# Regrouping of the pick accumulators in PSUM: group size, number of rotating buffers, and the PE and DVE schedules that follow from them

A Trainium2 kernel in raw Bass, reviewed for correctness before it was run.

## The reference

~~~python
import numpy as np
import jax
import jax.numpy as jnp
def _softmax(x, axis=-1):
    return jax.nn.softmax(x, axis=axis)
def _gelu(x):
    return jax.nn.gelu(x, approximate=True)
def _silu(x):
    return jax.nn.silu(x)
def _sigmoid(x):
    return jax.nn.sigmoid(x)
def _layernorm(x, axis=-1, eps=1e-05):
    m = jnp.mean(x, axis=axis, keepdims=True)
    v = jnp.var(x, axis=axis, keepdims=True)
    return (x - m) / jnp.sqrt(v + eps)
def _scatter_add(tgt, idx, src, axis=0):
    return tgt.at[idx].add(src)
def _segment_sum(src, seg, n):
    return jax.ops.segment_sum(src, seg, n)
kernel_name = 'mk_adj_resnorm_d1_adj_r2_5afd79'
def setup_inputs(seed: int=0):
    np.random.seed(seed)
    _w = jnp.asarray
    def _rec_inputs():
        import jax
        import jax.numpy as jnp
        _gk = jax.random.key(seed)
        x = -0.0005146 + 1 * jax.random.normal(jax.random.fold_in(_gk, 1), (8, 1024, 128), jnp.float32)
        _w = (1.0 + jnp.arange(1024, dtype=jnp.float32)) ** (-0.5)
        _w = _w / _w.mean()
        _pij = jnp.clip(0.0078125 * _w[:, None] * _w[None, :], 0.0, 1.0)
        _a = jax.random.uniform(jax.random.fold_in(_gk, 2), (8, 1024, 1024)) < _pij
        adj = _a.astype(jnp.int32)
        return (x, adj)
    x, adj = _rec_inputs()
    def _L0_gnn_setup():
        import jax, jax.numpy as jnp
        import numpy as np
        B, N, C, OUT, S = (4, 1024, 128, 128, 25)
        DENSITY = 0.008
        key = jax.random.key(seed)
        kA, kX, kW = jax.random.split(key, 3)
        A = jax.random.bernoulli(kA, DENSITY, (B, N, N)).astype(jnp.int32)
        X = jax.random.normal(kX, (B, N, C), dtype=jnp.float32)
        W = jax.random.normal(kW, (2 * C, OUT), dtype=jnp.float32) * np.float32(1.0 / np.sqrt(2 * C))
        b = jnp.zeros((OUT,), dtype=jnp.float32)
        return {'A': A, 'X': X, 'W': W, 'b': b}
    _L0_gnn_all = _L0_gnn_setup()
    _L0_gnn_in = {k: v for k, v in _L0_gnn_all.items() if k in ('W', 'b')}
    del _L0_gnn_all
    return {'x': x, 'adj': adj, 'L0_gnn_W': _L0_gnn_in['W'], 'L0_gnn_b': _L0_gnn_in['b']}
def reference(x, adj, L0_gnn_W, L0_gnn_b):
    import jax
    import jax.numpy as jnp
    def _L0_gnn_ref(A, X, W, b):
        import jax, jax.numpy as jnp
        import numpy as np
        B, N, C, OUT, S = (4, 1024, 128, 128, 25)
        DENSITY = 0.008
        mask = A != 0
        neg_inf = jnp.float32(-jnp.inf)
        pri = -jnp.arange(N, dtype=jnp.float32)
        scores = jnp.where(mask, pri, neg_inf)
        vals, idx = jax.lax.top_k(scores, S)
        valid = vals > neg_inf
        feats = jax.vmap(lambda x, i: x[i])(X, idx)
        feats = jnp.where(valid[..., None], feats, neg_inf)
        agg = feats.max(axis=2)
        degree = mask.sum(axis=-1)
        agg = jnp.where((degree <= S)[..., None], jnp.maximum(agg, 0.0), agg)
        h = jnp.concatenate([X, agg], axis=-1)
        out = jax.nn.relu(jnp.einsum('bnf,fo->bno', h, W) + b)
        return out
    x = _layernorm(x + _L0_gnn_ref(adj, x, L0_gnn_W, L0_gnn_b), axis=-1)
    return x
_drawn_inputs = setup_inputs
def setup_inputs(seed=0):
    import zlib
    import numpy as np
    out = dict(_drawn_inputs(seed))
    spreads = {'L0_gnn_b': (0.0, 0.1)}
    factors = {}
    for name, (base, spread) in spreads.items():
        noise = np.random.default_rng([zlib.crc32(name.encode()), seed]).standard_normal(out[name].shape)
        drawn = base * np.exp(spread * noise) if base else spread * noise
        out[name] = jnp.asarray(drawn.astype(out[name].dtype))
    for name, factor in factors.items():
        out[name] = (out[name] * factor).astype(out[name].dtype)
    return out
~~~

## The kernel before

This version passed the check below.

Parts that the change does not touch are left out, as marked.

~~~python
import concourse.bass as bass
from concourse import mybir
from contextlib import ExitStack
F32 = mybir.dt.float32
BF16 = mybir.dt.bfloat16
I32 = mybir.dt.int32
U32 = mybir.dt.uint32
ALU = mybir.AluOpType
ACT = mybir.ActivationFunctionType
AX = mybir.AxisListType
P = 128
K = 25
EPS = 1e-5
BIG = 3.0e38
MARK = 256
RANKS8 = 8
ROUNDS = -(-(K + 1) // RANKS8)
LAST_STEP = 2 * ROUNDS
BANK = 4
PARTS = 3
BANKS = 3
BUFFERS = 2
FRONT = 7
DEPTHS = {1: (12, 7, 6, 6, 6, 5, 5, 5),
          2: (9, 6, 5, 5, 5, 5, 5, 4), 3: (9, 6, 5, 5, 5, 5, 5, 4),
          4: (7, 5, 4, 4, 4, 4, 4, 4), 5: (7, 5, 4, 4, 4, 4, 4, 4),
          6: (7, 5, 4, 4, 4, 4, 4, 4), 7: (7, 5, 4, 4, 4, 4, 4, 4)}
DEEPER = 2
TURNS = {1: 0, 3: 1}
LOW = 6
HIGH_BLOCKS = 2
ACT_RANKS = 2
SHARED = {1: (((0, 11), (3, 5), (4, 6), (5, 5), (7, 5)), ((0, 12), (1, 7), (3, 6), (4, 5), (6, 5))),
          2: (((0, 9), (1, 5), (2, 5), (3, 5), (4, 5), (6, 5)), ((1, 6), (5, 5), (6, 4), (7, 4))),
          4: (((0, 7), (1, 5), (2, 4), (4, 4), (5, 4), (6, 4), (7, 4)), ((3, 4), (5, 3)), ((6, 3), (7, 3)))}
SHARED.update({3: SHARED[2], 5: SHARED[4], 6: SHARED[4], 7: SHARED[4]})
SHARES = max(len(shared) for shared in SHARED.values())
def banks(depths, shared):
    taken = {member for slot in shared for member in slot}
    own = [next(r for r in range(d + 1) if r == d or (kb, r + 1) in taken) for kb, d in enumerate(depths)]
    assert sum(own) + len(taken) == sum(depths)
    runs = [((kb, r, min(BANK, d - r)),) for kb, d in enumerate(own) for r in range(0, d, BANK)]
    runs.sort(key=lambda run: -run[0][2])
    filled = []
    for run in runs + [tuple((kb, r - 1, 1) for kb, r in slot) for slot in shared]:
        n = run[0][2]
        for bank in filled:
            used = max(piece[3] + piece[2] for piece in bank)
            if used + n <= BANK:
                break
        else:
            bank, used = [], 0
            filled.append(bank)
        for kb, r, n in run:
            for a, z in ((r, min(r + n, LOW)), (max(r, LOW), r + n)):
                if a < z:
                    bank.append((kb, a, z - a, used + a - r))
    return filled
def groups(depths, shared):
    filled = banks(depths, shared)
    filled.sort(key=lambda bank: max(r + n for kb, r, n, place in bank))
    count = -(-len(filled) // BANKS)
    first = [len(filled) * g // count for g in range(count + 1)]
    return [[(kb, r, n, BANK * h + place) for h, bank in enumerate(filled[first[g]:first[g + 1]])
             for kb, r, n, place in bank] for g in range(count)]
def build(nc, x, adj, W, b, out):
    B, N, C = x.shape
    NT = N // P
    MT = NT - 1
    MAIN = B * MT
    EXTRA = NT * DEEPER // (2 * BANK)
    LEVELS = 2
    VIOLS = NT + 1 + SHARES
    GROUPS = {s: groups(DEPTHS[s], SHARED[s]) for s in range(1, NT)}
    COUNT = {s: len(GROUPS[s]) for s in range(1, NT)}
    FIRST = {s: sum(COUNT[t] for t in range(1, s)) for s in range(1, NT)}
    BATCH_GROUPS = sum(COUNT.values())
    MAX_GROUPS = max(COUNT.values())
    HOTS = {s: DEPTHS[s][0] - ACT_RANKS for s in DEPTHS}
    RANKS = max(d[0] for d in DEPTHS.values())
    assert FRONT == MT
    SLOTS = {s: [max(n + place for kb, r, n, place in group) for group in GROUPS[s]] for s in GROUPS}
    assert all({place + k for kb, r, n, place in group for k in range(n)} == set(range(SLOTS[s][p]))
               for s in GROUPS for p, group in enumerate(GROUPS[s]))
    assert all(sum(piece[2] for group in GROUPS[s] for piece in group) == sum(DEPTHS[s]) for s in GROUPS)
    assert all(d[HIGH_BLOCKS] <= LOW and list(d) == sorted(d, reverse=True) for d in DEPTHS.values())
    KINDS = [[t for t in DEPTHS if DEPTHS[t] == d] for d in sorted(set(DEPTHS.values()), reverse=True)]
    def runs(depths):
        starts = [kb for kb in range(NT) if kb == 0 or depths[kb] != depths[kb - 1]]
        return list(zip(starts, starts[1:] + [NT]))
    ALIKE = [(min(alike), max(alike)) for alike in ([t for t in SHARED if SHARED[t] == SHARED[a]] for a in (1, 2, 4))]
    REACHES = 1 + sum(len(slot) for a, z in ALIKE for slot in SHARED[a])
    TABLES = 8 + sum(len(runs(DEPTHS[kind[0]])) for kind in KINDS)
    x_rows = x.rearrange("b n c -> (b n) c")
    x_tiles = x.rearrange("b (t p) c -> b p t c", p=P)
    out_tiles = out.rearrange("b (t p) c -> b p t c", p=P)
    adj_tiles = adj.rearrange("b (t p) n -> (b t) p n", p=P)
    ctx = ExitStack()
    with ctx:
        def sb(name, shape, dt):
            return ctx.enter_context(nc.sbuf_tensor(name, shape, dt))
        def psum(name, shape, dt):
            return ctx.enter_context(nc.psum_tensor(name, shape, dt))
        def sem(name):
            return ctx.enter_context(nc.semaphore(name))
        w_sb = sb("w_sb", [P, 2, C], F32)
        bias = sb("bias", [PARTS, C], F32)
        bias_rest = sb("bias_rest", [PARTS, C], F32)
        bias_part = sb("bias_part", [PARTS, PARTS, C], BF16)
        bias_row = sb("bias_row", [PARTS, PARTS, C], F32)
        bias_two = sb("bias_two", [PARTS, C], F32)
        bias_bf = sb("bias_bf", [PARTS, C], BF16)
        ones_row = sb("ones_row", [PARTS, P], BF16)
        ones_bf = sb("ones_bf", [P, 1], BF16)
        eps = sb("eps", [P, 1], F32)
        first_bias = sb("first_bias", [P, 1], F32)
        second_bias = sb("second_bias", [P, 1], F32)
        one = sb("one", [P, 1], F32)
        falling = sb("falling", [P, N], F32)
        row_base = sb("row_base", [P, B], F32)
        iota_work = sb("iota_work", [P, P], F32)
        ident = sb("ident", [P, P], F32)
        ident_bf = sb("ident_bf", [P, P], BF16)
        rank_of = sb("rank_of", [P, P], F32)
        rank_bf = sb("rank_bf", [P, P], BF16)
        depth_tab = sb("depth_tab", [P, LEVELS, MT, NT], F32)
        x_sb = sb("x_sb", [P, 2, NT, C], F32)
        x_part = sb("x_part", [P, 2, PARTS, NT, C], BF16)
        x_rest = sb("x_rest", [P, NT, C], F32)
        adj_sb = sb("adj_sb", [P, 2, N], I32)
        mask = sb("mask", [P, 2, N], BF16)
        maskT = sb("maskT", [P, 2, N], BF16)
        V = sb("V", [P, 2, MT, NT, P], BF16)
        hot = sb("hot", [P, 2, LOW, NT, P], BF16)
        hot_high = sb("hot_high", [P, 2, RANKS - LOW, HIGH_BLOCKS, P], BF16)
        distance = sb("distance", [P, NT, P], BF16)
        hotx = sb("hotx", [P, DEEPER, NT, P], BF16)
        viol = sb("viol", [P, LEVELS, MT, VIOLS], BF16)
        reach_tab = sb("reach_tab", [P, SHARES, MT * NT], F32)
        reached = sb("reached", [P, SHARES, MT * NT], F32)
        sharing = sb("sharing", [P, SHARES, MT], F32)
        degree = sb("degree", [P, MT], F32)
        vsum = sb("vsum", [1, LEVELS, MT], F32)
        level = sb("level", [1, 2, MT], I32)
        part = sb("part", [P, 2, P, MAX_GROUPS], F32)
        more = sb("more", [P, P, EXTRA], F32)
        agg_t = sb("agg_t", [P, 2, P], F32)
        xt_sb = sb("xt_sb", [P, 2, NT, P], F32)
        g_adj = [sb(f"g_adj{w}", [P, N], I32) for w in range(2)]
        g_score = [sb(f"g_score{w}", [P, N], F32) for w in range(2)]
        g_val = [sb(f"g_val{w}", [P, RANKS8 * ROUNDS], F32) for w in range(2)]
        g_pick = [sb(f"g_pick{w}", [P, K], F32) for w in range(2)]
        g_bound = [sb(f"g_bound{w}", [P, 2, 2], F32) for w in range(2)]
        g_idx = [sb(f"g_idx{w}", [P, K], I32) for w in range(2)]
        g_feat = [sb(f"g_feat{w}", [P, K, C], F32) for w in range(2)]
        g_max = [sb(f"g_max{w}", [P, C], F32) for w in range(2)]
        g_agg = [sb(f"g_agg{w}", [P, C], F32) for w in range(2)]
# ... lines 158 to 165 left out
        shift = sb("shift", [P, 2, NT], F32)
        pairs = [psum(f"pair{i}", [P, BANKS * BANK, P], F32) for i in range(BUFFERS)]
        p_V = psum("p_V", [P, N // 2], F32)
        misc = psum("misc", [P, 512], F32)
# ... lines 170 to 172 left out
        NV = LEVELS * MT * VIOLS
# ... lines 174 to 247 left out
        def slots_of(q, s, p):
            return pairs[(BATCH_GROUPS * q + FIRST[s] + p) % BUFFERS][:, 0:SLOTS[s][p]]
        def picked_two_before(i, q, s):
            return pair_no(i, q, s - 1, 0) if s > 1 else pair_no(i, q, 1, 0) - COUNT[MT]
        def ahead(i, q, s, k):
            t = s - 1 + k
# ... lines 254 to 256 left out
        SEQUENCE = [*range(1, MT), 0, MT]
        ORDER = {t: SEQUENCE.index(t) for t in range(NT)}
# ... lines 259 to 339 left out
        def _(pool):
# ... lines 341 to 387 left out
            GATHER = -(-K // 5)
# ... lines 389 to 621 left out
        def _(dve):
            def one_hots(i, q, s, ranks):
                u = par(q, s)
                m = pos(i, q, s)
                for r in ranks:
                    if r == ACT_RANKS:
                        if not (isinstance(m, int) and m < 2):
                            dve.wait_ge(s_pair, picked_two_before(i, q, s))
                        dve.wait_ge(s_V, 2 * m + 2)
                    blocks = sum(d > r for d in DEPTHS[s])
                    dst = hot[:, u, r, 0:blocks] if r < LOW else hot_high[:, u, r - LOW, 0:blocks]
                    dve.tensor_scalar(dst, V[:, q, s - 1, 0:blocks], float(r + 1 - MARK), None, ALU.is_equal
                                      ).then_inc(s_hot, 1)
            def reduce_group(i, q, s, p):
                dve.wait_ge(s_pair, pair_no(i, q, s, p) + 1)
                dve.tensor_reduce(part[:, par(q, s), :, p], slots_of(q, s, p).rearrange("f k i -> f i k"),
                                  AX.X, ALU.max).then_inc(s_used, 1)
            def extra_hots(q, s):
                for r in range(DEEPER):
                    for a, z in runs(DEPTHS[s]):
                        last = dve.tensor_scalar(hotx[:, r, a:z], V[:, q, s - 1, a:z],
                                                 float(DEPTHS[s][a] + r + 1 - MARK), None, ALU.is_equal)
                last.then_inc(s_hotx, 1)
            def extra_reduce(i, q, s):
                for p in range(EXTRA):
                    dve.wait_ge(s_xpair, EXTRA * pos(i, q, s) + p + 1)
                    dve.tensor_reduce(more[:, :, p], pairs[p][:, 0:2 * BANK]
                                      .rearrange("f k i -> f i k"), AX.X, ALU.max).then_inc(s_xused, 1)
                dve.drain()
                maxima = part[:, par(q, s), :, 0:EXTRA]
                dve.tensor_tensor(maxima, maxima, more[:, :, :], ALU.max).then_inc(s_xdone, 1)
            def step_written(batch, st):
                if st > 0:
                    dve.wait_ge(s_ex, LAST_STEP * batch + st)
            def extraction(w, batch, steps, bp, drained=True):
                def after_last(st):
                    if drained:
                        dve.drain()
                for st in steps:
                    if st == 0:
                        ins = dve.scalar_tensor_tensor(out=g_score[w][:, :], in0=g_adj[w][:, :], scalar=0.0,
                                                       in1=falling[:, :], op0=ALU.not_equal, op1=ALU.mult)
                    elif st < LAST_STEP:
                        r = (st - 1) // 2
                        val = g_val[w][:, RANKS8 * r:RANKS8 * (r + 1)]
                        after_last(st)
                        if st % 2:
                            ins = dve.max(val, g_score[w][:, :])
                        else:
                            ins = dve.match_replace(g_score[w][:, :], val, g_score[w][:, :], 0.0)
                    else:
                        val, pick = g_val[w], g_pick[w]
                        after_last(st)
                        dve.scalar_tensor_tensor(out=pick[:, :], in0=val[:, 0:K], scalar=0.0,
                                                 in1=val[:, 0:1].to_broadcast([P, K]),
                                                 op0=ALU.is_equal, op1=ALU.mult)
                        dve.tensor_scalar(g_bound[w][:, bp, 0:1], val[:, K:K + 1], 0.0, -BIG, ALU.is_gt, ALU.mult)
                        dve.tensor_scalar(g_bound[w][:, bp, 1:2], val[:, 0:1], 0.0, None, ALU.is_gt)
                        dve.drain()
                        dve.scalar_tensor_tensor(out=pick[:, :], in0=pick[:, :], scalar=1.0, in1=val[:, 0:K],
                                                 op0=ALU.max, op1=ALU.max)
                        dve.drain()
                        dve.scalar_tensor_tensor(out=g_idx[w][:, :], in0=pick[:, :], scalar=-1.0,
                                                 in1=row_base[:, bass.ds(batch, 1)].to_broadcast([P, K]),
                                                 op0=ALU.mult, op1=ALU.add
                                                 ).then_inc(s_idx0 if w == 0 else s_fidx, 1)
                        continue
                    if w == 0:
                        ins.then_inc(s_ex, 1)
            def gathered_max(w, bp, signal, steps):
                feat = g_feat[w]
                for st in steps:
                    if st > 0:
                        dve.drain()
                    if st < 3:
                        left = 12 >> st
                        dve.tensor_tensor(feat[:, 0:left], feat[:, 0:left], feat[:, left:2 * left], ALU.max)
                    elif st == 3:
                        dve.tensor_tensor(feat[:, 0:2], feat[:, 0:2], feat[:, 2:K:K - 3], ALU.max)
                    elif st == 4:
                        dve.tensor_tensor(g_max[w][:, :], feat[:, 0], feat[:, 1], ALU.max
                                          ).then_inc(s_g0max if w == 0 else s_fstep, 1)
                    else:
                        dve.tensor_scalar(g_agg[w][:, :], g_max[w][:, :], g_bound[w][:, bp, 0:1],
                                          g_bound[w][:, bp, 1:2], ALU.max, ALU.mult).then_inc(signal, 1)
            def redo(i, q, s):
                m = pos(i, q, s)
                dve.wait_ge(s_fadj, m + 1)
                extraction(1, 2 * i + q, range(LAST_STEP + 1), 0)
                dve.wait_ge(s_fg, m + 1)
                gathered_max(1, 0, s_fagg, range(6))
                dve.wait_ge(s_ft, m + 1)
                for p in range(COUNT[s]):
                    last = dve.tensor_copy(part[:, par(q, s), :, p], p_xt)
                last.then_inc(s_xdone, 1)
            def merge(i, q, s):
                m = pos(i, q, s)
                dve.wait_ge(s_used, pair_no(i, q, s, COUNT[s]))
                dve.wait_ge(s_xdone, m + 1)
                dve.tensor_reduce(agg_t[:, par(q, s)], part[:, par(q, s), :, 0:COUNT[s]], AX.X,
                                  ALU.max).then_inc(s_agg, 1)
            def count_violations(i, q):
                dve.wait_ge(s_cnt, MT * (2 * i + q + 1))
                if not is_first(i, q):
                    dve.wait_ge(s_relu, NT * (2 * i + q) - 1)
                cnt = p_cnt.rearrange("p (o t b) -> p o t b", o=1, b=NT)
                if is_first(i, q):
                    dve.wait_ge(s_reach, REACHES)
                dve.tensor_tensor(reached[:, :, :], p_cnt.rearrange("p (o c) -> p o c", o=1).to_broadcast([P, SHARES, MT * NT]),
                                  reach_tab[:, :, :], ALU.is_ge)
                for lv in range(LEVELS):
                    dve.tensor_tensor(viol[:, lv, :, 0:NT], cnt[:, 0], depth_tab[:, lv], ALU.is_gt)
                dve.tensor_reduce(degree[:, :], cnt[:, 0], AX.X, ALU.add)
                dve.drain()
                dve.tensor_reduce(sharing[:, :, :], reached.rearrange("p j (t b) -> p j t b", b=NT), AX.X, ALU.add)
                dve.drain()
                dve.tensor_scalar(viol[:, 1, :, NT + 1:].rearrange("p t j -> p j t"), sharing[:, :, :], 1.5, None, ALU.is_gt)
                for lv in range(LEVELS):
                    last = dve.tensor_scalar(viol[:, lv, :, NT], degree[:, :], float(K), None, ALU.is_gt)
                last.then_inc(s_viol, 1)
            def set_levels(i, q):
                dve.wait_ge(s_vp, 2 * i + q + 1)
                dve.tensor_reduce(vsum[:, :, :], p_viol.rearrange("p (l t b) -> p l t b", l=LEVELS, b=VIOLS),
                                  AX.X, ALU.add)
                dve.drain()
                dve.tensor_scalar(vsum[:, :, :], vsum[:, :, :], 1.0, None, ALU.min)
                dve.drain()
                dve.scalar_tensor_tensor(out=level[:, q], in0=vsum[:, 1], scalar=float(LEVELS), in1=vsum[:, 0],
                                         op0=ALU.mult, op1=ALU.max).then_inc(s_level, 1)
            def affine(q, count, a=0, z=NT):
                dve.wait_ge(s_std, count)
                dve.reciprocal(rstd[:, q, a:z], std[:, q, a:z])
                dve.drain()
                dve.tensor_tensor(shift[:, q, a:z], mean_neg[:, q, a:z], rstd[:, q, a:z], ALU.mult
                                  ).then_inc(s_affine, 1)
            GATHERED = {(6, 0): (0,), (6, 1): (1,), (6, 2): (2, 3), (7, 0): (4, 5)}
            EXTRACT = {1: {3: 0}, 2: {0: 1, 2: 2}, 3: {2: 3}, 4: {2: 4}, 5: {0: 5, 2: 6}, 6: {}, 7: {1: 7, 2: 8}}
            def step(i, q, last):
                ni, nq = following(i, q)
                pi, pq = preceding(i, q)
                begin = is_first(i, q)
                for s in range(1, NT):
                    m = pos(i, q, s)
                    nxt = (i, q, s + 1) if s < MT else None if last else (ni, nq, 1)
                    steps = {} if last else EXTRACT[s]
                    gaps = COUNT[s] - 1
                    for p in range(COUNT[s]):
                        if p in steps:
                            step_written(2 * i + q + 1, steps[p])
                        reduce_group(i, q, s, p)
                        if p == 0:
                            if s > 1:
                                merge(i, q, s - 1)
                            elif not begin:
                                merge(pi, pq, MT)
                        if s == 1 and p == 1:
                            count_violations(i, q)
                        if p == (1 if s > 1 else COUNT[s] - 1):
                            lv = load_level(i, q, s)
                        if (s, p) in GATHERED:
                            if GATHERED[s, p][0] == 0:
                                dve.wait_ge(s_g0, 16 * K * (2 * i + q + 1))
                            gathered_max(0, q, s_agg0, GATHERED[s, p])
                        if p < gaps and nxt:
                            one_hots(*nxt, range(ACT_RANKS + p * HOTS[nxt[2]] // gaps, ACT_RANKS + (p + 1) * HOTS[nxt[2]] // gaps))
                        if s == 1 and p == COUNT[s] - 2:
                            set_levels(i, q)
                        if p in steps:
                            if steps[p] == 0:
                                dve.wait_ge(s_ex, LAST_STEP * (2 * i + q + 1))
                                dve.wait_ge(s_adj0, 16 * (2 * i + q + 2))
                            extraction(0, 2 * i + q + 1, (steps[p],), nq, False)
                        if p == 0 and s == 6 and not begin:
                            affine(pq, 2 * i + q)
                    with dve.If(lv > 0):
                        with dve.If(lv < LEVELS):
                            extra_hots(q, s)
                            extra_reduce(i, q, s)
                            dve.sem_inc(s_fidx, 1)
                            dve.sem_inc(s_fagg, 1)
                        with dve.Else():
                            redo(i, q, s)
                            dve.sem_inc(s_hotx, 1)
                            dve.sem_inc(s_xused, EXTRA)
                    with dve.Else():
                        dve.sem_inc(s_hotx, 1)
                        dve.sem_inc(s_xused, EXTRA)
                        dve.sem_inc(s_xdone, 1)
                        dve.sem_inc(s_fidx, 1)
                        dve.sem_inc(s_fagg, 1)
            def first_V(t):
                dve.wait_ge(s_Vp, 2 * t)
                dve.tensor_copy(V[:, 0, t - 1], pairs[t % 2][:, 0:2 * BANK]
                                ).then_inc(s_V, 2)
            def load_level(i, q, s):
                if s == 1:
                    dve.wait_ge(s_level, 2 * i + q + 1)
                    dve.nop(nofuse=True)
                return dve.value_load(level[0:1, q, s - 1:s], min_val=0, max_val=LEVELS)
            dve.memset(viol[:, 0, :, NT + 1:], 0.0)
            dve.wait_ge(s_falling, 1)
            dve.wait_ge(s_adj0, 16)
            for st in range(LAST_STEP + 1):
                if st == LAST_STEP:
                    dve.wait_ge(s_tab, TABLES)
                step_written(0, st)
                extraction(0, 0, (st,), 0, False)
                t = st - (LAST_STEP - MT + 1)
                if t >= 1:
                    first_V(t)
            one_hots(0, 0, 1, range(ACT_RANKS, DEPTHS[1][0]))
            first_V(MT)
            run(dve, step)
            merge(B // 2 - 1, 1, MT)
            for part_no, (a, z) in enumerate(((0, MT), (MT, NT))):
                affine(1, B + part_no, a, z)
                dve.drain()
                for t in range(a, z):
                    dve.tensor_scalar(y_sb[:, 1, t], y_sb[:, 1, t], rstd[:, 1, t:t + 1], shift[:, 1, t:t + 1],
                                      ALU.mult, ALU.add).then_inc(s_norm, 1)
        @block.tensor
        def _(pe):
            def rank_product(i, q, s, h):
                n = pos(i, q, s)
                if h == 0:
                    pe.wait_ge(s_mT[par(q, s)], 16 * nth(i, q, s))
                pe.wait_ge(s_V, 2 * n + h)
                pe.matmul(p_V[:, :], rank_bf[:, :], maskT[:, par(q, s), h * N // 2:(h + 1) * N // 2],
                          start=True, stop=True).then_inc(s_Vp, 1)
            def count(i, q, s):
                n = pos(i, q, s)
                if s == 1 and not (isinstance(n, int) and n < 1):
                    pe.wait_ge(s_viol, 2 * i + q)
                pe.wait_ge(s_mT[par(q, s)], 16 * nth(i, q, s))
                for kb in range(NT):
                    c = (s - 1) * NT + kb
                    last = pe.matmul(p_cnt[:, c:c + 1], maskT[:, par(q, s), kb * P:(kb + 1) * P], ones_bf[:, :],
                                     start=True, stop=True)
                last.then_inc(s_cnt, 1)
            def pick(dst, q, kb, one_hot, signal=None, first=True, final=True):
                for part_no in range(PARTS):
                    last = pe.matmul(dst, x_part[:, q, part_no, kb], one_hot, start=(first and part_no == 0),
                                     stop=(final and part_no == PARTS - 1))
                if signal is not None:
                    last.then_inc(signal, 1)
            def pick_group(i, q, s, p):
                m = pos(i, q, s)
                u = par(q, s)
                start = isinstance(m, int) and m == 0
                if p == 0:
                    pe.wait_ge(s_hot2, m + 1)
                if ranks_needed(s, p) > max([ACT_RANKS] + [ranks_needed(s, g) for g in range(p)]):
                    pe.wait_ge(s_hot, hot_no(i, q, s, ranks_needed(s, p)))
                if start and p < 2:
                    pe.wait_ge(s_V, 2 * (MT - 1 + p))
                elif not (start and p < BUFFERS):
                    pe.wait_ge(s_used, pair_no(i, q, s, p) - BUFFERS + 1)
                pieces = GROUPS[s][p]
                for k, (kb, r, n, place) in enumerate(pieces):
                    one_hot = hot[:, u, r:r + n, kb] if r < LOW else hot_high[:, u, r - LOW:r - LOW + n, kb]
                    pick(slots_of(q, s, p)[:, place:place + n], q, kb, one_hot, s_pair if k == len(pieces) - 1 else None,
                         first=k == 0 or pieces[k - 1][3] != place,
                         final=k == len(pieces) - 1 or pieces[k + 1][3] != place)
            def extra_level(i, q, s):
                pe.wait_ge(s_hotx, pos(i, q, s) + 1)
                each = NT // EXTRA
                for p in range(EXTRA):
                    pe.wait_ge(s_used, pair_no(i, q, s, COUNT[s]))
                    dst = pairs[p][:, 0:2 * BANK].rearrange("f (k r) i -> f k r i", r=DEEPER)
                    for j in range(each):
                        kb = each * p + j
                        pick(dst[:, j], q, kb, hotx[:, :, kb], s_xpair if j == each - 1 else None)
            def turn_features(i, q, h):
                for t in range(4 * h, 4 * h + 4):
                    for part_no in range(PARTS):
                        last = pe.matmul(p_V[:, (t % 4) * P:(t % 4 + 1) * P], x_part[:, q, part_no, t], ident_bf[:, :],
                                         start=(part_no == 0), stop=(part_no == PARTS - 1))
                last.then_inc(s_xt, 1)
            def linear(xt, agg, signal):
                pe.matmul(p_out, xt, w_sb[:, 0], start=True, stop=False)
                pe.matmul(p_out, agg, w_sb[:, 1], start=False, stop=False)
                pe.matmul(p_out, ones_row[:, :], bias_bf[:, :], start=False, stop=True).then_inc(signal, 1)
            def out_free(i, q, order):
                if not (isinstance(i, int) and i == 0 and q == 0 and order <= 0):
                    pe.wait_ge(s_relu, NT * (2 * i + q) + order)
            def linear_main(i, q, s):
                m = pos(i, q, s)
                out_free(i, q, ORDER[s])
                pe.wait_ge(s_xtc, 2 * (2 * i + q) + s // 4 + 1)
                pe.wait_ge(s_agg, m + 1)
                linear(xt_sb[:, q, s], agg_t[:, par(q, s)], s_out)
            def violations(i, q):
                pe.wait_ge(s_viol, 2 * i + q + 1)
                pe.matmul(p_viol, ones_bf[:, :], viol[:, :, :, :].rearrange("p l t b -> p (l t b)"), start=True, stop=True).then_inc(s_vp, 1)
            def step(i, q, last):
                pi, pq = preceding(i, q)
                begin = is_first(i, q)
                for s in range(1, NT):
                    m = pos(i, q, s)
                    to_rank = ahead(i, q, s, FRONT)
                    copied = 2 * pos(*to_rank) + 2 if to_rank else 2 * MAIN
                    if s == 1:
                        pe.wait_ge(s_split, NT * (2 * i + q + 1))
                    pick_group(i, q, s, 0)
                    if to_rank:
                        rank_product(*to_rank, 0)
                    pick_group(i, q, s, 1)
                    if s > 1 and to_rank:
                        out_free(i, q, ORDER[s - 1])
                        count(*to_rank)
                    pick_group(i, q, s, 2)
                    if s > 1:
                        linear_main(i, q, s - 1)
                    if s in (*TURNS, MT):
                        pe.wait_ge(s_V, copied - 1 if to_rank else copied)
                    if s in TURNS:
                        turn_features(i, q, TURNS[s])
                    if s == MT:
                        pe.wait_ge(s_agg0, 2 * i + q + 1)
                        pe.transpose(p_xt, g_agg[0][:, :], ident[:, :]).then_inc(s_agg0t, 1)
                    if COUNT[s] > 3:
                        pick_group(i, q, s, 3)
                    if s in TURNS:
                        pe.wait_ge(s_xtc, 2 * (2 * i + q) + TURNS[s] + 1)
                    if s == MT:
                        pe.wait_ge(s_agg0c, 2 * i + q + 1)
                    if s == 1:
                        violations(i, q)
                    if to_rank:
                        rank_product(*to_rank, 1)
                    if s == 1:
                        pe.wait_ge(s_level, 2 * i + q + 1)
                        if not begin:
                            out_free(i, q, -1)
                        if to_rank:
                            count(*to_rank)
                        if not begin:
                            linear_main(pi, pq, MT)
                        pe.nop(nofuse=True)
                    if s == MT:
                        out_free(i, q, ORDER[0])
                        linear(xt_sb[:, q, 0], agg0_t[:, :], s_out0)
                    lv = pe.value_load(level[0:1, q, s - 1:s], min_val=0, max_val=LEVELS)
                    with pe.If(lv > 0):
                        with pe.If(lv < LEVELS):
                            extra_level(i, q, s)
                            pe.wait_ge(s_xused, EXTRA * (m + 1))
                            pe.sem_inc(s_ft, 1)
                        with pe.Else():
                            pe.sem_inc(s_xpair, EXTRA)
                            pe.wait_ge(s_fagg, m + 1)
                            pe.wait_ge(s_V, copied)
                            pe.transpose(p_xt, g_agg[1][:, :], ident[:, :]).then_inc(s_ft, 1)
                            pe.wait_ge(s_xdone, m + 1)
                    with pe.Else():
                        pe.sem_inc(s_xpair, EXTRA)
                        pe.sem_inc(s_ft, 1)
            pe.wait_ge(s_tab, TABLES)
            pe.wait_ge(s_tab2, 2)
            for s in range(1, NT):
                pe.wait_ge(s_mT[par(0, s)], 16 * nth(0, 0, s))
                if s > 2:
                    pe.wait_ge(s_V, 2 * (s - 2))
                for h in range(2):
                    pe.matmul(pairs[s % 2][:, BANK * h:BANK * (h + 1)], rank_bf[:, :], maskT[:, par(0, s), h * N // 2:(h + 1) * N // 2],
                              start=True, stop=True).then_inc(s_Vp, 1)
                count(0, 0, s)
            pe.wait_ge(s_const, 16)
            pe.wait_ge(s_bstep, 9)
            run(pe, step)
            linear_main(B // 2 - 1, 1, MT)
def kernel(x, adj, L0_gnn_W, L0_gnn_b):
    import numpy as np
    import concourse.bacc as bacc
    from concourse.bass_utils import run_bass_kernel_spmd as run
    nc = bacc.Bacc("TRN2", target_bir_lowering=False, num_devices=1)
    arrays, args = {}, []
    for name, a in (("x", x), ("adj", adj), ("W", L0_gnn_W), ("b", L0_gnn_b)):
        a = np.ascontiguousarray(a)
        arrays["in_" + name] = a
        args.append(nc.dram_tensor("in_" + name, a.shape, mybir.dt.from_np(a.dtype), kind="ExternalInput").ap())
    out = nc.dram_tensor("out", x.shape, F32, kind="ExternalOutput").ap()
    build(nc, *args, out)
    r = run(nc, [arrays], core_ids=[0])
    return r.results[0]["out"]
~~~

## The change

The six PSUM banks that hold picked features are redivided from two buffers of three banks into three buffers of two banks. TensorE can then run up to three groups ahead of the VectorE reductions, and each reduction is shorter. Steps now have four to six groups, so the PE loop gains a place for groups 4 and up. The steps of the gather extraction are moved to later group positions so that they stay spread over the batch.

~~~diff
--- before.py
+++ after.py
@@ -17,10 +17,10 @@
 ROUNDS = -(-(K + 1) // RANKS8)
 LAST_STEP = 2 * ROUNDS
 BANK = 4
 PARTS = 3
-BANKS = 3
-BUFFERS = 2
+BANKS = 2
+BUFFERS = 3
 FRONT = 7
 DEPTHS = {1: (12, 7, 6, 6, 6, 5, 5, 5),
           2: (9, 6, 5, 5, 5, 5, 5, 4), 3: (9, 6, 5, 5, 5, 5, 5, 4),
           4: (7, 5, 4, 4, 4, 4, 4, 4), 5: (7, 5, 4, 4, 4, 4, 4, 4),
@@ -754,9 +754,9 @@
                 dve.drain()
                 dve.tensor_tensor(shift[:, q, a:z], mean_neg[:, q, a:z], rstd[:, q, a:z], ALU.mult
                                   ).then_inc(s_affine, 1)
             GATHERED = {(6, 0): (0,), (6, 1): (1,), (6, 2): (2, 3), (7, 0): (4, 5)}
-            EXTRACT = {1: {3: 0}, 2: {0: 1, 2: 2}, 3: {2: 3}, 4: {2: 4}, 5: {0: 5, 2: 6}, 6: {}, 7: {1: 7, 2: 8}}
+            EXTRACT = {1: {4: 0}, 2: {1: 1, 4: 2}, 3: {3: 3}, 4: {3: 4}, 5: {1: 5, 3: 6}, 6: {}, 7: {1: 7, 3: 8}}
             def step(i, q, last):
                 ni, nq = following(i, q)
                 pi, pq = preceding(i, q)
                 begin = is_first(i, q)
@@ -948,8 +948,10 @@
                     if s == 1:
                         violations(i, q)
                     if to_rank:
                         rank_product(*to_rank, 1)
+                    for p in range(4, COUNT[s]):
+                        pick_group(i, q, s, p)
                     if s == 1:
                         pe.wait_ge(s_level, 2 * i + q + 1)
                         if not begin:
                             out_free(i, q, -1)
~~~

## The check

The check is the build for the chip, then a run in the instruction-level simulator with its race detector on. The run must end, and the outputs must be finite and agree with the reference within bounds. The ways it can end:

A. it passes
B. a data race: two accesses to the same memory (SBUF, PSUM or DRAM) that nothing orders, a PSUM bank conflict among them
C. a semaphore race: a wait that different increments can meet, or an increment or clear that is not ordered with a wait and can change what the wait sees
D. deadlock or hang: instructions wait on each other for ever, whether the build finds the cycle, the simulator stops, or the run times out
E. NaN or inf turns up in an output or on the way
F. wrong values: finite, but they differ from the reference by more than the check allows
G. a read of memory that was never written or still holds another tile's data, or an access out of bounds
H. the build refuses the kernel: no space, an operand or instruction that the hardware rules do not allow, or a check of the builder such as low-precision accumulation
I. the chip stops the program with an error

## The review, before the run

**Space and shapes.** `pairs` goes from 2×3 banks to 3×2 banks. With `p_V` and `misc` it still fills eight banks. The prologue and the extra level use `[:, 0:2 * BANK]`, eight slots, which is exactly one new buffer. `part` grows with `MAX_GROUPS` from 4 to 6, adding 2 KiB per partition. The visible SBUF tensors come to roughly 180 KiB, so this should fit.

**Group counts, worked through `banks` and `groups`.**
- Step 1 fills 11 banks, giving 6 groups.
- Steps 2 and 3 fill 9 banks each, giving 5 groups.
- Steps 4 to 7 fill 7 banks each, giving 4 groups.
- Every bank is full, no group exceeds two banks, and the slot asserts hold.
- `BATCH_GROUPS` = 6 + 10 + 16 = 32.

**PE and DVE coverage.** PE picks 0–2, then 3, then `range(4, COUNT[s])`, so every group is issued. The new `EXTRACT` positions all lie below `COUNT[s]`, and steps 0–8 each occur once in order. `one_hots` covers all ranks over `COUNT[s] - 1` gaps.

**Deadlock at step 1.** `violations` precedes picks 4 and 5. DVE runs `count_violations` at p = 1, `set_levels` at p = 4 and `load_level` at p = 5. PE waits for `s_level` only after pick 5. No cycle.

**Step 7.** Pick 3 now follows the wait on `s_agg0`. DVE raises it at (7, 0), which needs only pick 0. Safe.

**`misc` bank.** The new picks between `violations` and the `s_level` wait touch only `pairs`, so no new conflict arises there.

**Prologue hand-over.** `pairs[t % 2]` is last used by t = 6 and t = 7. The first picks wait for `s_V` 12 and 14. Buffer 2 is fresh at p = 2, and p = 3 waits for `s_used` 1. Safe.

**Extra level.** PE waits until all groups of the step are reduced, and later for `s_xused`. Safe.

**Rotation across loop trips: the least trusted place.** The buffer is `pairs[(BATCH_GROUPS * q + FIRST[s] + p) % BUFFERS]`, which does not contain `i`. The guard is `pe.wait_ge(s_used, pair_no(i, q, s, p) - BUFFERS + 1)`, which counts groups over the whole run. The two agree only if a trip's `2 * BATCH_GROUPS` groups are a multiple of `BUFFERS`. With two buffers that always held. Now it is 64 groups modulo 3, which is 1.

- The last group of trip 0 (q = 1, s = 7, p = 3) is number 63. It uses buffer 63 % 3 = 0.
- The first group of trip 1 is number 64. Its index restarts at 0, so it also uses buffer 0.
- Its wait is `s_used >= 62`, which says only that group 61 has been reduced. Safe reuse needs 64.
- Groups 65 and 66 use buffers 1 and 2, last held by 61 and 62, and wait for 63 and 64. They are safe, so only the first group of a trip is exposed.

Other waits before group 64 do not close the gap:
- `s_hot` is met early, because DVE makes all next-step one-hots at s = 7 in p = 0–2, before `reduce_group` of p = 3.
- `s_hot2` and `s_split` come from preparing the next operands, with no visible tie to that last reduction.
- `s_agg0` and `s_agg0c` follow the work at (7, 0).
- With level 0, both engines take the `Else` branch, where PE only increments semaphores.
- `run(pe, step)` and `run(dve, step)` are separate streams, and no barrier between trips is visible.

PE can therefore write slots 0–3 of `pairs[0]` while DVE still has to read slots 0–7 of group 63. This is an unordered write against a read in the same PSUM bank. It can occur at each of the three trip boundaries for B = 8. Left undetected, it would also corrupt the maxima of the last row block of batches 1, 3 and 5. The race detector should report it first.

Chances: A 5%, B 85%, C 1%, D 3%, E 0.5%, F 4%, G 0.5%, H 1%, I 0%.

Forecast: B

## The result

The version failed with a data race.

~~~text
PsumBankConflict: PSUM bank conflict (core 0): PE WRITE(pair0) and the earlier DVE READ(pair0) both use PSUM bank 0, partitions 0-31, and nothing orders them: the earlier instruction is DVE instruction #264 and engine PE is only synchronized with DVE instructions through #254. Two engines may not access one 2048-byte PSUM bank within the same 32-partition quadrant at the same time, reads included and whether or not their bytes overlap (here partitions 0-127 on DVE and 0-127 on PE): the bank is one single-ported RAM per partition and the hardware does not arbitrate. On trn2 the NEFF runs to completion and NRT reports TRAINIUM_NC_ERROR_TYPE_PSUM_COLLISION (NRT_EXEC_COMPLETED_WITH_ERR, code 1004), a colliding read can return corrupted data and a colliding Activation or DVE write is mostly dropped; measured for every pairing of a PE write, an Activation read or write and a DVE read or write in one block, clean across quadrants and across banks. Order the two with a semaphore wait, or put them on different banks. (neuron-cc's scheduler fences such pairs, in a pass concourse does not run; Tile serializes the accesses to each PSUM bank.)
Prior Instruction I-8974 : DVE TensorReduce wait:S[picked]>=64 out=[dt.float32@part_set+771:[[1536, 128], [6, 128]]] in=[dt.float32@pair0_set:[[1024, 128], [1, 128], [128, 8]]] op=AluOpType.max axis=AxisListType.X  update:S[picked_reduced]++1
Current Instruction I-14677 :  PE Matmult wait:S[picked_reduced]>=R[PE_tmp_14674] out=[dt.float32@pair0_set:[[1024, 128], [1, 512]]] in=[dt.bfloat16@hot_set:[[12288, 128], [1024, 4], [1, 128]], dt.bfloat16@x_part_set:[[6144, 128], [1, 128]]] start_tensor_calc=True stop_tensor_calc=False tile_size=(128, 128) tile_position=(0, 0) 
~~~

## The repair

A later version passed the same check. Against the failing version:

~~~diff
--- before.py
+++ after.py
@@ -241,18 +241,22 @@
         def pair_no(i, q, s, p):
             return 2 * BATCH_GROUPS * i + BATCH_GROUPS * q + FIRST[s] + p
         def hot_no(i, q, s, r):
             each = sum(HOTS.values())
             return 2 * each * i + each * q + sum(HOTS[t] for t in range(1, s)) + r - ACT_RANKS
         def ranks_needed(s, p):
             return max(r + n for kb, r, n, place in GROUPS[s][p])
         def slots_of(q, s, p):
             return pairs[(BATCH_GROUPS * q + FIRST[s] + p) % BUFFERS][:, 0:SLOTS[s][p]]
+        PLACES = [(BATCH_GROUPS * q + FIRST[s] + p) % BUFFERS for q in range(2) for s in range(1, NT) for p in range(COUNT[s])]
+        def since_last_use(q, s, p):
+            g = BATCH_GROUPS * q + FIRST[s] + p
+            return next(k for k in range(1, len(PLACES)) if PLACES[g - k] == PLACES[g])
         def picked_two_before(i, q, s):
             return pair_no(i, q, s - 1, 0) if s > 1 else pair_no(i, q, 1, 0) - COUNT[MT]
         def ahead(i, q, s, k):
             t = s - 1 + k
             b = q + t // MT
             i, q, s = i + b // 2, b % 2, t % MT + 1
             return None if isinstance(i, int) and 2 * i + q >= B else (i, q, s)
         SEQUENCE = [*range(1, MT), 0, MT]
         ORDER = {t: SEQUENCE.index(t) for t in range(NT)}
@@ -869,19 +873,19 @@
                 u = par(q, s)
                 start = isinstance(m, int) and m == 0
                 if p == 0:
                     pe.wait_ge(s_hot2, m + 1)
                 if ranks_needed(s, p) > max([ACT_RANKS] + [ranks_needed(s, g) for g in range(p)]):
                     pe.wait_ge(s_hot, hot_no(i, q, s, ranks_needed(s, p)))
                 if start and p < 2:
                     pe.wait_ge(s_V, 2 * (MT - 1 + p))
                 elif not (start and p < BUFFERS):
-                    pe.wait_ge(s_used, pair_no(i, q, s, p) - BUFFERS + 1)
+                    pe.wait_ge(s_used, pair_no(i, q, s, p) - since_last_use(q, s, p) + 1)
                 pieces = GROUPS[s][p]
                 for k, (kb, r, n, place) in enumerate(pieces):
                     one_hot = hot[:, u, r:r + n, kb] if r < LOW else hot_high[:, u, r - LOW:r - LOW + n, kb]
                     pick(slots_of(q, s, p)[:, place:place + n], q, kb, one_hot, s_pair if k == len(pieces) - 1 else None,
                          first=k == 0 or pieces[k - 1][3] != place,
                          final=k == len(pieces) - 1 or pieces[k + 1][3] != place)
             def extra_level(i, q, s):
                 pe.wait_ge(s_hotx, pos(i, q, s) + 1)
                 each = NT // EXTRA
~~~

## Which parts matter

Each of these was run through the same check:

- only the part of the repair at lines 250 to 250 (from `def picked_two_before(i, q, s):`) of the failing version: failed with a data race, as before

## Why

**The fault.** Two lines describe the rotation of the pick buffers, and after the change they disagree at a trip boundary.

- The buffer: `return pairs[(BATCH_GROUPS * q + FIRST[s] + p) % BUFFERS][:, 0:SLOTS[s][p]]`. It has no `i`, so the index restarts in every trip.
- The guard: `pe.wait_ge(s_used, pair_no(i, q, s, p) - BUFFERS + 1)`. Here `pair_no` counts over the whole run through `2 * BATCH_GROUPS * i`.

The guard assumes that a buffer was last used `BUFFERS` groups ago. Across a boundary this holds only if `2 * BATCH_GROUPS` is a multiple of `BUFFERS`. With `BUFFERS = 2` that was always so. Now the steps have 6, 5, 5, 4, 4, 4 and 4 groups, so `BATCH_GROUPS` is 32, a trip has 64 groups, and 64 % 3 = 1.

**The message, counted out.** The read waits `S[picked]>=64`, so its `pair_no` is 63. Its output is at `part_set+771`. One half of `part` is 128 × 6 = 768 elements, so this is half 1, p = 3. That is i = 0, q = 1, s = 7, p = 3, in `pairs[63 % 3]` = `pairs[0]`.

The write starts at offset 0 of both `hot_set` and `x_part_set`, with four ranks: q = 0, block 0, ranks 0 to 3. This fits the first pick of group 64, whose index is again 0. Its wait is 64 − 3 + 1 = 62, which proves only that group 61 was reduced.

The DVE numbers agree. Going back from #264 there are four one-hots, the reduction of group 62, one extraction `max`, three one-hots and the reduction of group 61. That places the reduction of group 61 at #254 if waits and value loads carry no number. The tool says that PE is synchronized "only" through #254.

**The repair.** The line that removes the fault is the new wait, `pair_no(i, q, s, p) - since_last_use(q, s, p) + 1`. `since_last_use` walks back through `PLACES`; a negative index wraps to the end of the list, which stands for the previous trip.

- Index 0 in a later trip: the distance is 1, so group 64 waits for 64 and group 63 has been reduced.
- Indices 1 and 2: the distance is 4. Groups 65 and 66 wait for 62 and 63, so their last holders, 61 and 62, are reduced. The old waits of 63 and 64 were stricter than needed.
- All others: the distance is 3, as before.

This is a cure. The PE write is now held until the last reader of that buffer has finished. The definitions of `PLACES` and `since_last_use` change nothing alone: the run with only that part failed with a data race as before. The wait line cannot be built without them, so both parts are needed. The repair leaves the added picks for p ≥ 4 and the new `EXTRACT` positions untouched, and they have no part in the fault.

**Not settled.** The tool reports a missing order, not a measured overlap or a wrong output. The cost of putting two successive groups in one buffer at each boundary is not shown. An index that rotates over the whole run, or a group count per trip divisible by three, would also make the guard's assumption hold; neither was run.

## On a chip

Yes, if the two instructions' accesses to the bank overlap in time: the Trainium skill's page "PSUM — Partial Sum Buffer" says that a TensorE write and a VectorE read in one bank and quadrant raise a collision error and that the read mostly returns wrong data. Even without overlap in one cycle, a matmul that lands before the reduction replaces the picked features that the maximum needs, which follows from the code. How often the chip's timing would allow this is not shown.

## The review in hindsight

The review was right. The deciding step was to set the index against the guard: it saw that the index "does not contain `i`" while the wait "counts groups over the whole run", and then computed 64 modulo 3. It named groups 63 and 64, the wait of 62 and the buffer `pairs[0]`, and the tool's wait value for the read, output offset and buffer bear out the groups and the buffer. The message shows the PE wait only as a register, but its synchronization through #254 agrees with 62.

It then looked for another wait that might order the pair by chance, through `s_hot`, `s_hot2`, `s_split`, `s_agg0` and the level-0 branch. For `s_hot2` and `s_split` it could only say that there was "no visible tie", because their producers are in lines left out above. The tool closed that point by reporting no synchronization past #254.

Its separate finding that groups 65 and 66 were safe also holds. The repair even loosens their waits by one.

## What to carry to other kernels

When the number of rotating buffers changes, check that the groups of one loop trip are a multiple of the new number if the buffer index restarts in each trip and the reuse wait is "count minus buffers". A reuse wait of "count minus buffers" covers the previous use of that buffer only where that use lies at least that many groups back, so compute the distance for the first groups of a second trip. Two buffers with an even group count hide this assumption. For PSUM, the last reader on another engine must be ordered before the new write even when that write touches only one of the banks that it reads, if both use the same 32-partition quadrant of it.
